# A change to a kernel

A Trainium2 kernel in raw Bass. Each change is traced through the code before it is run; then its result is given, and at the end why.

## The inputs

The reference program's inputs, by name, type and shape:

~~~text
x: float32 [12500, 32]
src: int32 [200000]
dst: int32 [200000]
edge_attr3_2x32: float32 [200000, 2, 32]
L0_gnn_W_l_in: float32 [64, 32]
L0_gnn_b_l_in: float32 [64]
L0_gnn_W_r_in: float32 [64, 32]
L0_gnn_W_l_out: float32 [32, 64]
L0_gnn_b_l_out: float32 [32]
L0_gnn_W_r_out: float32 [32, 64]
L1_gnn_W1: float32 [32, 32]
L1_gnn_b1: float32 [32]
L1_gnn_W2s: float32 [32, 64]
L1_gnn_b2s: float32 [64]
L1_gnn_W2d: float32 [32, 64]
L1_gnn_b2d: float32 [64]
L1_gnn_attn: float32 [1, 2, 32]
~~~

## The kernel

This version passes the check below. Parts that the changes do not touch are left out, as marked.

~~~python
import concourse.bass as bass
from concourse import mybir
from concourse.alu_op_type import AluOpType as ALU
from contextlib import ExitStack
F32 = mybir.dt.float32
I32 = mybir.dt.int32
BF16 = mybir.dt.bfloat16
F16 = mybir.dt.float16
ACT = mybir.ActivationFunctionType
AX = mybir.AxisListType
DVE_ENGINE = [mybir.EngineType.DVE]
SP_ENGINE = [mybir.EngineType.SP]
P = 128
HEAD = 4
K = 4
GROUP = P * K
WINDOW = 128
SLOTS = 4
SG = 2
ST = SG * K
IG = SLOTS * SG
F = 32
HID = 64
H = 2
ROW = HID + H
PART = 3
BEFORE = 3
# ... lines 28 to 33 left out
SCRATCH = 16432
CLAMPED = "set-up clamps the starts"
NOWHERE = 1 << 20
CLASSES = ((2, 64, 64), (3, 84, 42), (4, 64, 32), (5, 72, 24), (6, 63, 21), (7, 72, 18), (8, 80, 16), (9, 84, 14),
           (10, 96, 12), (11, 66, 11), (12, 50, 10), (13, 99, 9), (14, 18, 9), (14, 48, 8), (15, 64, 8))
FIRST_TILES = 912
HEAD_TILES = sum(tiles for _, tiles, _ in CLASSES)
WIDEST = max(span for span, _, _ in CLASSES)
ALL_HIGHS = 100
# ... lines 43 to 50 stand in the diff
def class_ranges():
    tile = 0
    for span, tiles, per_block in CLASSES:
        yield span, slice(tile, tile + tiles), pieces_of(span)
        tile += tiles
def piece_range(pieces):
    own = [tiles for _, tiles, n in class_ranges() if n == pieces]
    return slice(own[0].start, own[-1].stop)
class Head:
    def __init__(self):
        self.blocks, self.units, self.items = [], [], []
        tile = 0
        for span, tiles, per_block in CLASSES:
            pieces = pieces_of(span)
            size = span * ALL_HIGHS // pieces
# ... lines 66 to 82 left out
class Plan:
    def __init__(self, head, read, blocks):
        self.read, self.blocks = read, head.blocks[:blocks]
        self.first_unit = head.blocks[read]["first"]
        self.first_item = head.units[self.first_unit]["banks"][0][0]
        self.end_unit = head.blocks[blocks - 1]["end"]
        self.end_item = head.units[self.end_unit - 1]["banks"][1][0] + 1
        self.order, self.products, self.parts_at, self.window_at, self.add_at, self.units_at = [], {}, {}, {}, {}, {}
# ... lines 91 to 94 left out
        self.place = {b: j for j, b in enumerate(self.order)}
        self.steps = len(self.weight) + 8
        self.made_by, units = [], 0
        for step in range(self.steps + LEAD):
            units += len(self.units_at.get(step, ()))
            self.made_by.append(units)
    def counted(self, head, blocks):
        self.order = list(range(blocks))
        self.weight = [self.cost(head, u) for u in range(self.end_unit)]
        self.units_at = {u: [u] for u in range(self.end_unit)}
        for b in range(blocks):
            after = head.blocks[b]["end"]
            if b + 1 < blocks:
                length = head.blocks[b + 1]["end"] - head.blocks[b]["end"] - 2
            else:
                length = 4
            for i in range(length):
                self.products.setdefault(after + i, []).append((b, i, length))
            self.ends(b, after + length + 1)
        for step in range(len(self.weight)):
            for _, _, length in self.products.get(step, ()):
# ... lines 116 to 126 stand in the diff
                    at = begin + (u - first) * (step - 1 - begin) // (end - first)
                    self.units_at.setdefault(at, []).append(u)
                    self.weight[at] += self.cost(head, u)
                self.products.setdefault(step, []).append((b, 0, 1))
                self.weight[step] += 66.0 * ALL_HIGHS
# ... lines 132 to 142 stand in the diff
    def buffer(self, b):
        return b % 2 if not self.read else int(b >= self.read)
    def ends(self, b, after):
        self.parts_at.setdefault(after, []).append(b)
        self.window_at.setdefault(after + 1, []).append(b)
        self.add_at.setdefault(after + 2, []).append(b)
    def tiles(self, count):
        whole, at, adds, n, done = sum(self.weight), {}, {}, 0, 0
# ... lines 151 to 159 left out
def sizes(n_nodes, n_edges):
    iters = -(-n_edges // (GROUP * IG))
    groups = iters * IG
    rows = groups // K
# ... lines 164 to 169 left out
class Link:
    def __init__(self, engine, sem):
        self.engine, self.sem, self.count, self.base = engine, sem, 0, 0
    def __call__(self, instruction):
        instruction.then_inc(self.sem, 1)
        self.count += 1
        self.engine.wait_ge(self.sem, self.base + self.count)
    def iteration(self, i, per_iteration, before):
        self.base, self.count = i * per_iteration + before, 0
    def after(self, total):
        self.base, self.count = 0, total
def wide(ap, at, shape):
    return ap.unsqueeze(at).to_broadcast(shape)
def build(nc, x, src, dst, edge_attr, wl_in, bl_in, wr_in, wl_out, bl_out, wr_out,
          w1, b1, w2s, b2s, w2d, b2d, attn, out):
    N, E = x.shape[0], src.shape[0]
    IT, G, J, NCH = sizes(N, E)
    LONG = K * GROUP
    NK = NCH * K
# ... lines 189 to 200 left out
    with ExitStack() as whole:
        def sb(name, shape, dt=F32, ctx=whole):
            return ctx.enter_context(nc.sbuf_tensor(name, shape, dt))
# ... lines 204 to 209 left out
        def new_sem(ctx, name):
            sem = ctx.enter_context(nc.semaphore(name))
            spent.append(sem.num)
# ... lines 213 to 219 left out
        ident = sb("ident", [P, P])
        iota = sb("iota", [P, WINDOW])
# ... lines 222 to 232 left out
        table_a = sb("table_a", [P, NCH * GROUP])
        scratch = sb("scratch", [P, SCRATCH])
        nodes = sb("nodes", [P, NCH, K, F])
# ... lines 236 to 240 left out
        head = Head()
# ... lines 242 to 245 left out
        COUNTS = NK * P
        count_dram = nc.dram_tensor("count_scratch", (head.first_blocks, P, NK * P), BF16, kind="Internal").ap()
        head_win = sb("head_win", [1, HB], I32)
        head_rel = sb("head_rel", [P, HB])
        at = COUNTS
        head_key, at = scratch[:, at:at + HT], at + HT
        head_low, at = scratch[:, at:at + HT], at + HT
        count_up, at = scratch[:, at:at + WIDEST * NK // 2].bitcast(F16), at + WIDEST * NK // 2
        sums, at = scratch[:, at:at + 2 * F].rearrange("p (w f) -> p w f", w=2), at + 2 * F
        places, at = scratch[:, at:at + 2 * WINDOW].rearrange("p (w q) -> p w q", w=2), at + 2 * WINDOW
        lows, at = scratch[:, at:at + RING * P].bitcast(BF16).rearrange("p (i w q) -> p i w q", i=RING, w=2), at + RING * P
        assert at <= SCRATCH
        flat_rest = rest[:, :, :, :].rearrange("p c k f -> p (c k) f")
# ... lines 259 to 264 left out
        BIG_W = 2 * F + 2 * ROW
        w_big, add_big = (nodes[:, :, :, :].rearrange("p c k f -> p (c k f)")[:, i * BIG_W:(i + 1) * BIG_W]
                          for i in range(2))
        with ExitStack() as ctx:
# ... lines 269 to 297 left out
            ps_s = ctx.enter_context(nc.psum_tensor("ps_starts", [P, 2, 512], F32))
# ... lines 299 to 340 left out
            turned = new_sem(ctx, "turned")
# ... lines 342 to 464 left out
            def _(dve):
# ... lines 466 to 522 left out
                for span, tiles, per_block in CLASSES:
# ... lines 524 to 526 left out
                    placed = dve.tensor_scalar(head_win_f[:, b:b + blocks], starts[:, ::per_block], float(N), None,
# ... lines 528 to 538 left out
                dve.tensor_copy(head_win[:, :], head_win_f[:, :]).then_inc(limits_ready, 1)
                for pieces in (2, 4):
                    own = piece_range(pieces)
# ... lines 542 to 554 left out
                for pieces in (1, 2, 4):
                    own = piece_range(pieces)
# ... lines 557 to 576 left out
                for i, (span, tiles, per_block) in enumerate(CLASSES):
                    blocks = tiles // per_block
                    columns = head_rel[0:per_block * span, b:b + blocks]
# ... lines 580 to 612 left out
            def _(pe):
                def turn(v):
# ... lines 615 to 625 left out
                    t.then_inc(turned, 1)
# ... lines 627 to 661 left out
                pe.transpose(ps_w[0:HID, 2, HID:HID + F], w_rows[0:F, 2, :], ident[0:F, 0:F]).then_inc(w_turned, 1)
# ... lines 663 to 666 left out
                pe.transpose(ps_b[0:1, 0:P], worst[:, :], ident[:, :]).then_inc(bad_turned, 1)
# ... lines 668 to 673 left out
        def segment_sum_pass(tag, table_dram, values, carry, plan, store):
# ... lines 675 to 678 left out
            read = plan.read
# ... lines 680 to 682 left out
            with ExitStack() as ctx:
                counts = scratch[:, 0:COUNTS].bitcast(BF16).rearrange("p (w a q) -> p w a q", w=2, a=NK)
                ring = e_tab[:, :, :, :].rearrange("p g k h -> p (g k h)").bitcast(BF16)
                cells = ring[:, 0:RING * WIDEST * NK].rearrange("p (i q) -> p i q", i=RING)
                ps_c = [ctx.enter_context(nc.psum_tensor(f"{tag}_ps_c{i}", [P, 2, 512], F32)) for i in range(3)]
                ps_d = ctx.enter_context(nc.psum_tensor(f"{tag}_ps_d", [P, 512], F32))
                ps_s = ctx.enter_context(nc.psum_tensor(f"{tag}_ps_s", [P, 512], F32))
                sem = lambda n: new_sem(ctx, f"{tag}_{n}")
                gathered = by_slot[tag]
                def slot_sums(i, g):
                    return ps_s[i % 2 * F:(i % 2 + 1) * F, g * WINDOW:(g + 1) * WINDOW]
# ... lines 694 to 709 stand in the diff
                    for i in range(EARLY if store else 0, slots):
                        s = i % SLOTS
                        if i >= SLOTS:
                            pool.wait_ge(summed, i - SLOTS + 1)
                        pool.sem_inc(opened, 1)
                        for t in range(real_tiles(n0 + i)):
                            g, k = (n0 + i) * SG + t // K, t % K
                            pool.indirect_dma_start(
                                out=gath[:, s, t, 0:F], out_offset=None, in_=table_dram,
                                in_offset=bass.IndirectOffsetOnAxis(ap=src_idx[:, g, k:k + 1], axis=0),
                            ).then_inc(gathered[s], 16)
                @block.sync
                def _(sp):
                    for b in range(len(plan.blocks) if store else 0):
                        sp.wait_ge(kept, kept_before(b))
                        sp.dma_start(count_dram[b, :, :], counts[:, b % 2, :, :].rearrange("p a q -> p (a q)"))\
# ... lines 726 to 741 stand in the diff
                        for part in range(3):
                            for h, rows in enumerate(halves):
                                if part:
                                    act.wait_ge(less, (part - 1) * len(halves) + h + 1)
                                act.activation(parts[:, rows, part * F:(part + 1) * F], values[:, rows, :], ACT.Copy)\
                                   .then_inc(cut, 1)
                    def lend_onehot(i):
                        if i >= 2:
                            act.wait_ge(summed, i - 1)
                        for t in range(ST):
                            g, k = (n0 + i) * SG + t // K, t % K
                            far = act.activation(onehot[:, i % 2, t, :], iota[:, :], ACT.Square,
                                                 bias=dst_rel[:, g, k:k + 1], scale=-1.0)
                        far.then_inc(distant, 1)
                        act.wait_ge(distant, i + 1)
                        act.activation(onehot[:, i % 2, :, :], onehot[:, i % 2, :, :], ACT.Relu,
                                       bias=unit_col[:, 0:1], scale=-2.0).then_inc(lent_ready, 1)
                    def keep(u):
                        unit = head.units[plan.first_unit + u]
# ... lines 761 to 767 stand in the diff
                        elif not read:
                            act.wait_ge(padded, 1)
                        act.wait_ge(counted, u + 1)
                        if unit["pieces"] == 1:
                            to = counts[:, w, :, unit["column"]:unit["column"] + 2 * d]\
                                .rearrange("p a (h d) -> p h a d", h=2)
                        else:
                            to = counts[:, w, unit["highs"], unit["column"]:unit["column"] + d]\
                                .rearrange("p (h a) d -> p h a d", h=2)
                        act.activation(to, ps_c[u % pairs][:, :, 0:q].rearrange("p h (d a) -> p h a d", d=d),
                                       ACT.Copy).then_inc(kept, 1)
                    if store:
                        act.activation(parts[:, :, 0:F], values, ACT.Copy).then_inc(cut, 1)
# ... lines 781 to 786 stand in the diff
                            act.activation(parts[:, :, part * F:(part + 1) * F], carry, ACT.Copy).then_inc(cut, 1)
                        c, odd = divmod(step - TURN, APART)
                        if store and 0 <= c < NCH and not odd:
                            act.wait_ge(turned, c + 1)
                            act.activation(table_a[3 * F:4 * F, c * GROUP:(c + 1) * GROUP]
                                           .rearrange("f (p k) -> f k p", k=K),
                                           ps_s[3 * F:4 * F, :].rearrange("f (k p) -> f k p", k=K), ACT.Identity,
                                           bias=b_out[3 * F:4 * F, 0:1])\
                               .then_inc(placed, 1)
# ... lines 796 to 801 left out
                def _(pe):
                    def count(step):
                        for at in plan.units_at.get(step, ()):
                            unit, u = head.units[at], at - plan.first_unit
                            q = unit["size"]
                            pe.wait_ge(cells_made, unit["banks"][1][0] + 1 - plan.first_item)
                            if u >= pairs:
                                pe.wait_ge(kept, u - pairs + 1)
                            for h, (item, i, at) in enumerate(unit["banks"]):
                                m = pe.matmul(ps_c[u % pairs][:, h, 0:q], lows[:, item % RING, i, :],
                                              cells[:, item % RING, at:at + q], start=True, stop=True)
                            m.then_inc(counted, 1)
                    for step in range(plan.steps):
                        if store:
                            count(step)
                        c, odd = divmod(step - TURN + 2, APART)
                        if store and 0 <= c < NCH and not odd:
                            if c:
                                pe.wait_ge(placed, c)
                            for k in range(K):
# ... lines 822 to 847 stand in the diff
                            columns, j = head.blocks[b]["columns"], plan.place[b]
# ... lines 849 to 855 stand in the diff
                                if i < lent:
                                    pe.wait_ge(lent_ready, i + 1)
                                else:
                                    pe.wait_ge(onehot_ready, i - lent + 1)
                                if i >= 2:
                                    pe.wait_ge(tail_added, (i - 1) * SG)
                                pe.wait_ge(gathered[i % SLOTS], (i // SLOTS * ST + real_tiles(n0 + i)) * 16)
                            m = pe.matmul(slot_sums(i, t // K), gath[:, i % SLOTS, t, 0:F],
                                          onehot[:, i % 2, t, :], start=(t % K == 0), stop=(t % K == K - 1))
                            if t == ST - 1:
                                m.then_inc(summed, 1)
                @block.vector
                def _(dve):
                    def make_onehot(i):
                        if i >= 2:
                            dve.wait_ge(summed, i - 1)
                        dve.tensor_tensor(
                            onehot[:, i % 2, :, :], wide(iota[:, :], 1, [P, ST, WINDOW]),
                            wide(dst_rel[:, (n0 + i) * SG:(n0 + i + 1) * SG, :].rearrange("p g k -> p (g k)"), 2,
                                 [P, ST, WINDOW]), ALU.is_equal).then_inc(onehot_ready, 1)
                    def make_cells(n):
                        item = head.items[n]
                        if n - RING >= plan.first_item:
                            dve.wait_ge(counted, head.items[n - RING]["last"] + 1 - plan.first_unit)
                        first, both = item["tiles"][0], len(item["tiles"])
                        for i, tile in enumerate(item["tiles"]):
                            width = item["span"] * NK
                            d = dve.tensor_scalar(cells[:, n % RING, i * width:(i + 1) * width], count_up[:, 0:width],
                                                  head_key[:, tile:tile + 1], None, ALU.is_equal)
                        if both == 2:
                            d = dve.tensor_tensor(lows[:, n % RING, :, :], wide(count_up[:, 0:P], 1, [P, 2, P]),
                                                  wide(head_low[:, first:first + 2], 2, [P, 2, P]), ALU.is_equal)
                        else:
# ... lines 889 to 894 stand in the diff
                    for part in range(0 if store else 2):
                        for h, rows in enumerate(halves):
# ... lines 897 to 903 stand in the diff
                        while made < plan.end_item and head.items[made]["first"] < (
                                plan.first_unit + plan.made_by[step + LEAD]):
                            make_cells(made)
                            made += 1
                        if store and step in (1, 5):
                            dve.wait_ge(cut, step // 4 + 1)
# ... lines 910 to 915 stand in the diff
                            if j >= 2:
                                dve.wait_ge(windowed, j - 1)
                            columns = head.blocks[b]["columns"]
                            dve.tensor_scalar(places[0:columns, j % 2, :], iota[0:columns, :],
                                              head_rel[0:columns, b:b + 1], None, ALU.is_equal)
                            dve.tensor_reduce(sums[0:columns, j % 2, :], product_of(j)[0:columns, :]
                                              .rearrange("p (w f) -> p f w", w=3), AX.X, ALU.add).then_inc(summed_up, 1)
                        for b in plan.add_at.get(step, ()):
                            first = nc.values_load_multi_w_load_instructions(
                                head_win[0:1, b:b + 1], engines=DVE_ENGINE, min_val=0, max_val=N,
                                skip_runtime_bounds_check_because=CLAMPED)[1][0]
                            dve.wait_ge(windowed, plan.place[b] + 1)
                            if plan.place[b]:
# ... lines 929 to 936 stand in the diff
                                make_onehot(i + 1)
                        for i in adds.get(step, ()):
                            if i % SLOTS == 0:
                                last = min(G, (n0 + i + SLOTS) * SG)
                                starts = nc.values_load_multi_w_load_instructions(
                                    win[0:1, (n0 + i) * SG:last], engines=DVE_ENGINE, min_val=0, max_val=N,
                                    skip_runtime_bounds_check_because=CLAMPED)[1]
                            dve.wait_ge(summed, i + 1)
                            for g in range(SG):
                                if not store and tails_added:
                                    dve.wait_ge(tail_added, tails_added)
                                elif i >= 2 or g:
# ... lines 949 to 954 stand in the diff
        general_e = e_tab[:, BEFORE:BEFORE + G, :, :]
        NB = NK
        SLOT = SG * GROUP
        nc_general = {"min_val": 0, "max_val": 1}
        def only_if_general(engine):
            return engine.If(engine.value_load(general[0:1, 0:1], **nc_general) != 0)
        def done(engine, instruction, sem, count):
            instruction.then_inc(sem, 1)
            engine.wait_ge(sem, count)
        def general_sum(tag, rows, table, slots, fill, cleared):
            with ExitStack() as ctx:
# ... lines 966 to 968 left out
                zeroed, begun, dst_in, asked, onehot_ready, summed, added, stepped = map(sem, (
# ... lines 970 to 979 left out
                def _(sp):
                    def body(n, left):
                        sp.wait_ge(asked, n + 1)
                        sp.dma_start(rel[:, :], dcol_dram[:, bass.ds(n * ST, ST)]).then_inc(dst_in, 16)
# ... lines 984 to 997 left out
                def _(pe):
                    def body(n, left):
                        pe.wait_ge(programs["filled"], (n + 1) * programs["signals"])
                        pe.sem_inc(begun, 1)
                        with pe.Fori(0, NB) as b:
                            pe.wait_ge(onehot_ready, n * NB + b + 1)
# ... lines 1004 to 1006 left out
                            m.then_inc(summed, 1)
                    over(pe, body)
                @block.vector
                def _(dve):
                    with only_if_general(dve):
                        done(dve, dve.memset(table[0:cleared, :], 0.0), zeroed, 1)
                    def body(n, left):
                        programs["vector"](dve, n)
                        dve.wait_ge(dst_in, (n + 1) * 16)
                        dve.sem_inc(begun, 1)
                        with dve.Fori(0, NB) as b:
                            step = n * NB + b + 1
                            dve.tensor_tensor(onehot[:, 0, :, :], wide(iota[:, :], 1, [P, ST, WINDOW]),
                                              wide(rel[:, :], 2, [P, ST, WINDOW]), ALU.is_equal)\
                               .then_inc(onehot_ready, 1)
                            dve.wait_ge(summed, step)
# ... lines 1023 to 1029 left out
        def gathering(tag, table_dram, width):
            gathered = alone[tag]
            def fill(ctx, asked):
# ... lines 1033 to 1035 left out
                def on_gpsimd(pool, n):
                    pool.wait_ge(asked, n + 1)
                    pool.sem_inc(opened, 1)
# ... lines 1039 to 1046 left out
        def general_scores():
            gathered = alone["scores"]
            with ExitStack() as ctx:
                near = sb("general_dst", [P, ST], F32, ctx)
                sem = lambda n: new_sem(ctx, f"ge_{n}")
                asked, dst_in, indices, opened, link_sem, scored, stored = map(sem, (
# ... lines 1053 to 1055 left out
                def _(sp):
                    with only_if_general(sp):
                        with sp.Fori(0, NS) as n:
                            sp.wait_ge(asked, n + 1)
                            sp.dma_start(near[:, :], dcol_dram[:, bass.ds(n * ST, ST)]).then_inc(dst_in, 16)
# ... lines 1061 to 1065 left out
                def _(pool):
                    with only_if_general(pool):
                        with pool.Fori(0, NS) as n:
                            pool.wait_ge(indices, n + 1)
                            pool.sem_inc(opened, 1)
# ... lines 1071 to 1098 left out
        def general_softmax():
            with ExitStack() as ctx:
# ... lines 1101 to 1109 left out
                number_in, link_sem, stats_ready, stored, begun = map(
# ... lines 1111 to 1137 left out
                def _(pool):
                    with only_if_general(pool):
                        pool.iota(idx_buf[:, 0, 0:1], [[0, 1]], base=0, channel_multiplier=1).then_inc(number_in, 1)
                @block.vector
                def _(dve):
                    link = Link(dve, link_sem)
                    with only_if_general(dve):
# ... lines 1145 to 1148 left out
                        for which, s in enumerate(passes):
                            with dve.Fori(0, J) as q:
# ... lines 1151 to 1154 left out
                                with dve.Fori(0, NB) as b:
# ... lines 1156 to 1161 left out
                                    sums = stats[:, bass.ds(b, 1), H:2 * H].rearrange("p b h -> p (b h)")
# ... lines 1163 to 1171 left out
                        sums = stats[:, :, H:2 * H]
# ... lines 1173 to 1175 left out
        def messages():
            gathered = alone["messages"]
            def fill(ctx, asked):
                near = sb("general_near", [P, ST], F32, ctx)
                exps = sb("general_exps", [P, ST, H], F32, ctx)
                weight = sb("general_weight", [P, ST, H], F32, ctx)
# ... lines 1182 to 1188 left out
                def on_sync(sp, n, left):
                    sp.dma_start(near[:, :], dcol_dram[:, bass.ds(n * ST, ST)]).then_inc(near_in, 16)
                    for g in range(SG):
                        parts = min(P, max(0, left - g * GROUP) // K)
# ... lines 1193 to 1243 left out
        parts = sb("parts", [P, NK, 3 * F], BF16, early)
        segment_sum_pass("sum_x", x, flat_nodes, flat_rest, Plan(head, 0, head.first_blocks), True)
        general_sum("all_x", F, table_a, E, gathering("all_x", x, F), 3 * F)
        with ExitStack() as ctx:
            at, y_sb = 0, flat_rest
            columns, at = scratch[0:F + 1, at:at + BIG_W], at + BIG_W
# ... lines 1250 to 1395 left out
        with ExitStack() as ctx:
# ... lines 1397 to 1407 left out
            firsts = scratch[0:J + 1, LONG:LONG + K]
            placed = scratch[0:J + 1, LONG + K:LONG + K + LONG // 2].bitcast(F16)
# ... lines 1410 to 1500 left out
        AGROUPS = 64
        assert PART * IG + BEFORE <= SROWS and IT > PART + 3
        with ExitStack() as ctx:
            def take(at, *shape):
                size = 1
# ... lines 1506 to 1536 left out
            weight = sb("weight", [P, SLOTS, ST * H], F32, ctx)
            bias = sb("bias", [P, SLOTS, ST * H], F32, ctx)
            total = sb("total", [P, SLOTS, ST * H], F32, ctx)
            ends = sb("ends", [P, 4], F32, ctx)
# ... lines 1541 to 1549 left out
            ps_s = ctx.enter_context(nc.psum_tensor("ps_s", [P, K, P], F32))
            ps_r = ctx.enter_context(nc.psum_tensor("ps_r", [P, 512], F32))
            def sem(n):
                return new_sem(ctx, f"e_{n}")
            gathered = by_slot["scores"]
            fd_loaded = [sem(f"fd_loaded{s}") for s in range(SLOTS)]
            onehot_ready, opened = sem("onehot_ready"), sem("opened")
# ... lines 1557 to 1563 left out
            loaded = [sem(f"loaded{s}") for s in range(SLOTS)]
            (multiplied, top_ready, bias_ready, exp_done, sum_ready, rec_ready, msg_ready, oh_msg_ready, summed,
             added) = map(sem, ("multiplied", "top_ready", "bias_ready", "exp_done", "sum_ready", "rec_ready",
                                "msg_ready", "oh_msg_ready", "summed", "added"))
            centred, scaled, distant = sem("centred"), sem("scaled"), sem("distant")
# ... lines 1569 to 1610 left out
            def stretches(part):
                lo = part * PART * IG - (SG if part else 0)
                hi = min(G, (part + 1) * PART * IG)
                cut = min(hi, (lo // AGROUPS + 1) * AGROUPS)
# ... lines 1615 to 1630 left out
            def _(sp):
# ... lines 1632 to 1646 left out
                def before(it, messages=True):
                    if not isinstance(it, tuple):
                        starts[:] = nc.values_load_multi_w_load_instructions(
                            win[0:1, bass.ds(it * IG, IG)], engines=SP_ENGINE, min_val=0, max_val=N,
                            skip_runtime_bounds_check_because=CLAMPED)[1]
# ... lines 1652 to 2137 left out
def kernel(**inputs):
# ... lines 2139 to 2143 left out
    for name in _INS:
        a = np.ascontiguousarray(inputs[name])
        arrays[f"in_{name}"] = a
        args.append(nc.dram_tensor(f"in_{name}", a.shape, mybir.dt.from_np(a.dtype), kind="ExternalInput").ap())
# ... lines 2148 to 2150 left out
~~~

## The check

Each version is built for the chip and then run in the instruction-level simulator with its race detector on. The run must end, and the outputs must be finite and agree with the reference within bounds. A version can fail by a data race, a semaphore race, a deadlock, NaN or inf, wrong values, a read of memory that it has not written, or a refusal by the build. The simulator fills memory that was never written with NaN and refuses most reads of bytes that still belong to an earlier tile.

## Change 1, to the kernel above

~~~diff
--- before.py
+++ after.py
@@ -43,8 +43,10 @@
 BANK = 512
 RING = 4
 LEAD = 2
-QUARTERS = 4
-SHARES = 2 * QUARTERS
+TOGETHER = 4
+HIGHS = 10
+PIECES = ALL_HIGHS // HIGHS
+HELD_PIECES = 4
 EARLY = SLOTS
 def pieces_of(span):
     return next(n for n in (1, 2, 4) if span * ALL_HIGHS // n <= BANK)
@@ -116,11 +118,19 @@
                 self.weight[step] += 66.0 * ALL_HIGHS / length
     def mixed(self, head, blocks):
         own = blocks - self.read
-        self.weight = [66.0 * ALL_HIGHS / SHARES] * (SHARES * self.read) + [0.0]
+        self.groups = [list(range(b, min(b + TOGETHER, self.read))) for b in range(0, self.read, TOGETHER)]
+        count = len(self.groups)
+        self.weight, self.pieces_at = [], {}
+        self.copy_at, self.turn_at, self.spread_at, self.windows_at, self.adds_at = {}, {}, {}, {}, {}
+        for r, group in enumerate(self.groups):
+            for i in range(PIECES):
+                self.pieces_at[len(self.weight)] = (r, i)
+                self.weight.append(HIGHS * (P * len(group) / 2.4 + 10.0))
+        self.weight.append(0.0)
         begin, c = 0, 0
-        for r in range(self.read + 1):
-            step = r * SHARES
-            if c < own and (c + 1) * self.read <= r * own:
+        for r in range(count + 1):
+            step = r * PIECES
+            while c < own and (c + 1) * count <= r * own:
                 b = self.read + c
                 first, end = head.blocks[b]["first"], head.blocks[b]["end"]
                 for u in range(first, end):
@@ -132,11 +142,10 @@
                 self.order.append(b)
                 self.ends(b, step + 1)
                 begin, c = step, c + 1
-            if r < self.read:
-                for i in range(SHARES):
-                    self.products.setdefault(step + i, []).append((r, i, SHARES))
-                self.order.append(r)
-                self.ends(r, step + SHARES)
+            if r < count:
+                for table, later in ((self.copy_at, 0), (self.turn_at, 1), (self.spread_at, 2), (self.windows_at, 3),
+                                     (self.adds_at, 4)):
+                    table[step + PIECES + later] = r
         assert c == own
     def cost(self, head, u):
         return 2 * (head.units[u]["size"] / 2.4 + 20.0)
@@ -694,16 +703,42 @@
                 def place_of(i):
                     return slice(i % 2 * F, (i % 2 + 1) * F) if store else slice(2 * F, 3 * F)
                 def product_of(j):
-                    return ps_c[2][:, 0, 0:3 * F] if read and j % 2 else ps_d[:, 0:3 * F]
+                    return ps_c[2][:, 1, 0:3 * F] if read else ps_d[:, 0:3 * F]
+                def group_product(r):
+                    return (ps_c[2][:, 0, :] if r % 2 else ps_d[:, :])[0:3 * F, 0:len(plan.groups[r]) * P]
+                def window_of(i=None):
+                    if i is None:
+                        return ps_s[0:F, 2 * WINDOW:3 * WINDOW] if read else ps_s[2 * F:3 * F, 0:WINDOW]
+                    return ps_s[2 * F:3 * F, i * WINDOW:(i + 1) * WINDOW]
+                def piece_of(n):
+                    q = n % HELD_PIECES
+                    size = TOGETHER * HIGHS * P
+                    held = counts[:, 0, :, :].rearrange("p a q -> p (a q)")[:, q * size:(q + 1) * size] if q < 2 else more[q - 2]
+                    blocks = len(plan.groups[n // PIECES])
+                    return held[:, 0:blocks * HIGHS * P].rearrange("p (b a q) -> p b a q", b=blocks, q=P)
                 opened, padded, cells_made, counted, kept, cut, less, multiplied, summed_up, windowed, \
-                    head_added, onehot_ready, summed, tail_added, turned, placed, quarter_used, distant, lent_ready = map(sem, (
+                    head_added, onehot_ready, summed, tail_added, turned, placed, distant, lent_ready = map(sem, (
                         "opened", "padded", "cells_made", "counted", "kept", "cut", "less", "multiplied",
                         "summed_up", "windowed", "head_added", "onehot_ready", "summed", "tail_added", "turned", "placed",
-                        "quarter_used", "distant", "lent_ready"))
+                        "distant", "lent_ready"))
                 stored = [sem("stored0"), last_stored]
                 halves = [slice(i * NK // 2, (i + 1) * NK // 2) for i in range(2)]
                 cuts = 3 if store else 3 * len(halves)
-                loaded = [sem(f"loaded{q}") for q in range(QUARTERS)]
+                loaded = [sem(f"loaded{q}") for q in range(HELD_PIECES)]
+                piece_used, group_done, group_copied, group_turned, group_spread, group_windowed, group_added, \
+                    stack_made = map(sem, ("piece_used", "group_done", "group_copied", "group_turned", "group_spread",
+                                           "group_windowed", "group_added", "stack_made"))
+                if read:
+                    size = TOGETHER * HIGHS * P // 2
+                    more = [nodes[:, :, :, :].rearrange("p c k f -> p (c k f)")[:, 2 * BIG_W:2 * BIG_W + size].bitcast(BF16),
+                            flat_rest.rearrange("p a f -> p (a f)")[:, 0:size].bitcast(BF16)]
+                    at = TOGETHER * HIGHS * P
+                    assert at + TOGETHER * (P + WINDOW + F) + F <= COUNTS // 2
+                    feature_rows, at = scratch[0:3 * F, at:at + TOGETHER * P], at + TOGETHER * P
+                    group_places, at = scratch[:, at:at + TOGETHER * WINDOW].rearrange("p (b q) -> p b q", q=WINDOW), at + TOGETHER * WINDOW
+                    group_sums, at = scratch[:, at:at + TOGETHER * F].rearrange("p (b f) -> p b f", f=F), at + TOGETHER * F
+                    stack = scratch[0:3 * F, at:at + F]
+                    group_ps = ps_c[2][:, 1, P:P + TOGETHER * F].rearrange("p (b f) -> p b f", f=F)
                 block = ctx.enter_context(nc.Block())
                 @block.gpsimd
                 def _(pool):
@@ -726,16 +761,16 @@
                           .then_inc(stored[b % 2], 16)
                     if store:
                         sp.wait_ge(stored[0], (len(plan.blocks) + 1) // 2 * 16)
-                    for b in range(read):
-                        for i in range(QUARTERS):
-                            if b and i == QUARTERS - 1:
-                                sp.wait_ge(multiplied, plan.place[b - 1] + 1)
-                            elif b:
-                                sp.wait_ge(quarter_used, (b - 1) * (QUARTERS - 1) + i + 1)
-                            rows = slice(NK * i // QUARTERS, NK * (i + 1) // QUARTERS)
-                            sp.dma_start(counts[:, 0, rows, :].rearrange("p a q -> p (a q)"),
-                                         count_dram[b, :, rows.start * P:rows.stop * P])\
-                              .then_inc(loaded[i], 16)
+                    for n in range(len(plan.groups) * PIECES if read else 0):
+                        r, i = divmod(n, PIECES)
+                        group, rows = plan.groups[r], slice(i * HIGHS * P, (i + 1) * HIGHS * P)
+                        if n >= HELD_PIECES:
+                            sp.wait_ge(piece_used, n - HELD_PIECES + 1)
+                        elif n == 3:
+                            sp.wait_ge(cut, cuts)
+                        sp.dma_start(piece_of(n).rearrange("p b a q -> p b (a q)"),
+                                     count_dram[group[0]:group[-1] + 1, :, rows].rearrange("b p q -> p b q"))\
+                          .then_inc(loaded[n % HELD_PIECES], 16)
                 @block.scalar
                 def _(act):
                     if not store:
@@ -761,7 +796,7 @@
                         b, q, d = unit["block"], unit["size"], unit["span"]
                         w = plan.buffer(b)
                         if read and b > read:
-                            act.wait_ge(multiplied, plan.place[b - 1] + 1)
+                            act.wait_ge(multiplied, plan.place[b])
                         elif not read and b >= 2:
                             act.wait_ge(multiplied, b - 1)
                             act.wait_ge(stored[w], b // 2 * 16)
@@ -781,6 +816,13 @@
                     for i in range(min(lent, 1)):
                         lend_onehot(i)
                     for step in range(plan.steps):
+                        if read and step in plan.copy_at:
+                            r = plan.copy_at[step]
+                            act.wait_ge(group_done, r + 1)
+                            if r:
+                                act.wait_ge(group_turned, r)
+                            act.activation(feature_rows[:, 0:len(plan.groups[r]) * P], group_product(r), ACT.Copy)\
+                               .then_inc(group_copied, 1)
                         if store and step in (4, 8):
                             act.wait_ge(less, step // 4)
                             part = step // 4
@@ -822,26 +864,58 @@
                                 m = pe.matmul(ps_s[3 * F:4 * F, k * P:(k + 1) * P], values[:, c * K + k, :], ident[:, :],
                                               start=True, stop=True)
                             m.then_inc(turned, 1)
+                        if read and step in plan.turn_at:
+                            r = plan.turn_at[step]
+                            pe.wait_ge(group_copied, r + 1)
+                            if r:
+                                pe.wait_ge(group_spread, r)
+                            else:
+                                pe.wait_ge(stack_made, 3)
+                            for i, b in enumerate(plan.groups[r]):
+                                m = pe.matmul(group_ps[:, i, :], feature_rows[:, i * P:(i + 1) * P], stack[:, :],
+                                              start=True, stop=True)
+                            m.then_inc(group_turned, 1)
+                        if read and step in plan.windows_at:
+                            r = plan.windows_at[step]
+                            pe.wait_ge(group_spread, r + 1)
+                            if r:
+                                pe.wait_ge(group_added, sum(map(len, plan.groups[:r])))
+                            for i, b in enumerate(plan.groups[r]):
+                                columns = head.blocks[b]["columns"]
+                                m = pe.matmul(window_of(i), group_sums[0:columns, i, :], group_places[0:columns, i, :],
+                                              start=True, stop=True)
+                            m.then_inc(group_windowed, 1)
+                        if read and step in plan.pieces_at:
+                            r, i = plan.pieces_at[step]
+                            n = r * PIECES + i
+                            pe.wait_ge(loaded[n % HELD_PIECES], n // HELD_PIECES * 16 + 16)
+                            if n == 0:
+                                pe.wait_ge(cut, cuts)
+                            if i == 0 and r >= 2:
+                                pe.wait_ge(group_copied, r - 1)
+                            for a in range(HIGHS):
+                                m = pe.matmul(group_product(r).rearrange("p (b q) -> p b q", q=P),
+                                              parts[:, i * HIGHS + a, :], piece_of(n)[:, :, a, :],
+                                              start=(i == 0 and a == 0), stop=(i == PIECES - 1 and a == HIGHS - 1))
+                            m.then_inc(piece_used, 1)
+                        if read and step - 1 in plan.pieces_at and plan.pieces_at[step - 1][1] == PIECES - 1:
+                            r = plan.pieces_at[step - 1][0]
+                            pe.wait_ge(piece_used, (r + 1) * PIECES)
+                            pe.sem_inc(group_done, 1)
                         for b, i, length in plan.products.get(step, ()):
                             j = plan.place[b]
                             if i == 0:
                                 if b >= read:
                                     pe.wait_ge(kept, kept_before(b))
-                                if j == 0:
+                                if store and j == 0:
                                     pe.wait_ge(cut, cuts)
-                                if read and j >= 2:
-                                    pe.wait_ge(summed_up, j - 1)
-                                elif not read and j:
+                                if j:
                                     pe.wait_ge(summed_up, j)
-                            if b < read and i % 2 == 0:
-                                pe.wait_ge(loaded[i // 2], b * 16 + 16)
                             for a in range(NK * i // length, NK * (i + 1) // length):
                                 m = pe.matmul(product_of(j), counts[:, plan.buffer(b), a, :], parts[:, a, :],
                                               start=(a == 0), stop=(a == NK - 1))
                             if i == length - 1:
                                 m.then_inc(multiplied, 1)
-                            elif b < read and i % 2:
-                                m.then_inc(quarter_used, 1)
                         if not store:
                             count(step)
                         for b in plan.window_at.get(step, ()):
@@ -849,7 +923,7 @@
                             pe.wait_ge(summed_up, j + 1)
                             if j >= 1:
                                 pe.wait_ge(head_added, j)
-                            pe.matmul(ps_s[2 * F:3 * F, 0:WINDOW], sums[0:columns, j % 2, :], places[0:columns, j % 2, :],
+                            pe.matmul(window_of(), sums[0:columns, j % 2, :], places[0:columns, j % 2, :],
                                       start=True, stop=True).then_inc(windowed, 1)
                         for i, t in taken.get(step, ()):
                             if t == 0:
@@ -889,6 +963,12 @@
                             d = dve.tensor_scalar(lows[:, n % RING, 0, :], count_up[:, 0:P],
                                                   head_low[:, first:first + 1], None, ALU.is_equal)
                         d.then_inc(cells_made, 1)
+                    if read:
+                        dve.tensor_copy(stack[:, :], ident[0:3 * F, 0:F]).then_inc(stack_made, 1)
+                        for i in (1, 2):
+                            dve.wait_ge(stack_made, i)
+                            dve.tensor_tensor(stack[:, :], stack[:, :], ident[0:3 * F, i * F:(i + 1) * F], ALU.add)\
+                               .then_inc(stack_made, 1)
                     if not read:
                         unused = scratch[:, 0:COUNTS].rearrange("p (c q) -> p c q", q=P // 2)
                         dve.memset(unused[:, :, 56:], 0.0).then_inc(padded, 1)
@@ -897,7 +977,7 @@
                             dve.wait_ge(cut, part * len(halves) + h + 1)
                             dve.tensor_tensor(values[:, rows, :], values[:, rows, :],
                                               parts[:, rows, part * F:(part + 1) * F], ALU.subtract).then_inc(less, 1)
-                    made, starts, heads_added, tails_added = plan.first_item, [], 0, 0
+                    made, starts, heads_added, tails_added, groups_added = plan.first_item, [], 0, 0, 0
                     if not lent:
                         make_onehot(0)
                     for step in range(plan.steps):
@@ -910,6 +990,34 @@
                             part = step // 4
                             dve.tensor_tensor(carry, values if part == 0 else carry,
                                               parts[:, :, part * F:(part + 1) * F], ALU.subtract).then_inc(less, 1)
+                        if read and step in plan.spread_at:
+                            r = plan.spread_at[step]
+                            dve.wait_ge(group_turned, r + 1)
+                            if r:
+                                dve.wait_ge(group_windowed, r)
+                            for i, b in enumerate(plan.groups[r]):
+                                dve.tensor_scalar(group_places[:, i, :], iota[:, :], head_rel[:, b:b + 1], None,
+                                                  ALU.is_equal)
+                            blocks = len(plan.groups[r])
+                            dve.tensor_copy(group_sums[:, 0:blocks, :], group_ps[:, 0:blocks, :])\
+                               .then_inc(group_spread, 1)
+                        if read and step in plan.adds_at:
+                            r = plan.adds_at[step]
+                            group = plan.groups[r]
+                            firsts = nc.values_load_multi_w_load_instructions(
+                                head_win[0:1, group[0]:group[-1] + 1], engines=DVE_ENGINE, min_val=0, max_val=N,
+                                skip_runtime_bounds_check_because=CLAMPED)[1]
+                            dve.wait_ge(group_windowed, r + 1)
+                            if tails_added:
+                                dve.wait_ge(tail_added, tails_added)
+                            if heads_added:
+                                dve.wait_ge(head_added, heads_added)
+                            for i, b in enumerate(group):
+                                if groups_added:
+                                    dve.wait_ge(group_added, groups_added)
+                                to = table_a[2 * F:3 * F, bass.ds(firsts[i], WINDOW)]
+                                dve.tensor_tensor(to, to, window_of(i), ALU.add).then_inc(group_added, 1)
+                                groups_added += 1
                         for b in plan.parts_at.get(step, ()):
                             j = plan.place[b]
                             dve.wait_ge(multiplied, j + 1)
@@ -929,8 +1037,10 @@
                                 dve.wait_ge(head_added, plan.place[b])
                             if not store and tails_added:
                                 dve.wait_ge(tail_added, tails_added)
+                            if groups_added:
+                                dve.wait_ge(group_added, groups_added)
                             to = table_a[2 * F:3 * F, bass.ds(first, WINDOW)]
-                            dve.tensor_tensor(to, to, ps_s[2 * F:3 * F, 0:WINDOW], ALU.add).then_inc(head_added, 1)
+                            dve.tensor_tensor(to, to, window_of(), ALU.add).then_inc(head_added, 1)
                             heads_added += 1
                         for i, t in taken.get(step, ()):
                             if t == 0 and lent <= i + 1 < slots:
@@ -949,6 +1059,8 @@
                                     dve.wait_ge(tail_added, i * SG + g if g else (i - 1) * SG)
                                 if not store and heads_added:
                                     dve.wait_ge(head_added, heads_added)
+                                if groups_added:
+                                    dve.wait_ge(group_added, groups_added)
                                 to = table_a[place_of(i), bass.ds(starts[i % SLOTS * SG + g], WINDOW)]
                                 dve.tensor_tensor(to, to, slot_sums(i, g), ALU.add).then_inc(tail_added, 1)
                                 tails_added += 1
~~~

### Trace

1. Hunks in order.
- Constants: `TOGETHER = 4`, `HIGHS = 10`, `PIECES = 10`, `HELD_PIECES = 4` replace `QUARTERS` and `SHARES`.
- `mixed`: read blocks go in groups of four, ten steps each, and leave `order` and `products`; `if` becomes `while`.
- `mixed` end: `copy_at`, `turn_at`, `spread_at`, `windows_at`, `adds_at` at `step + PIECES + 0..4`.
- Views: `product_of` moves to `ps_c[2][:, 1]`; new `group_product`, `window_of`, `piece_of`, `more`, `feature_rows`, `group_places`, `group_sums`, `stack`, `group_ps`; eight new semaphores.
- Sync: piece loads on `loaded[n % 4]`.
- Scalar `keep`: `multiplied` threshold rewritten.
- Scalar: copy of `group_product(r)` to `feature_rows`.
- Tensor: turn, window and piece matmuls, `group_done`; `cut` wait limited to `store`; `summed_up` wait is `j`.
- Tensor: head window goes to `window_of()`.
- Vector: `stack` built; `groups_added`; spread and add stages.
- Vector: head and tail adds wait on `group_added`.

2. Space. `slot_sums` and the loop `range(NK * i // length, ...)` give no value of `NK`; `PIECES * HIGHS = ALL_HIGHS = 100` fixes the assumed `NK = 100`, so `COUNTS = 12800` words and `counts[:, 0]` is words 0 to 6399. Pieces 0 and 1 take 2 × 5120 bf16 = words 0 to 5119. `feature_rows` 5120 to 5631, `group_places` to 6143, `group_sums` to 6271, `stack` to 6303; the assert reads 6304 <= 6400. `nodes` holds 3200 words; `more[0]` is 392 to 2951 with `BIG_W = 196`, clear of `w_big` and `add_big`. `more[1]` is words 0 to 2559 of 3200. All fit.

3. Reuse of `rest` and `nodes`. `y_sb = flat_rest` suggests `values` of the read pass lies under `more[1]`. Load `n == 3` waits `cut >= cuts = 6`. The last copies of each half wait `less >= (part - 1) * 2 + h + 1`, so `cut = 6` follows all four subtractions and all reads of `values`. Load `n == 2` into `nodes` has no wait; no printed line of the read branch touches `nodes` or `carry`, and the second call of `segment_sum_pass` is left out.

4. Piece ring. Load 4 waits `piece_used >= 1`, the last matmul of piece 0; load 13 (slot 1) waits `piece_used >= 10`, piece 9, also slot 1. Tensor waits `loaded[1] >= 13 // 4 * 16 + 16 = 64`, the fourth load of that slot. One DMA per semaphore is in flight, as the Trainium skill, DMA: Bandwidth & Descriptors, demands. Closed by `sp.wait_ge(piece_used, n - HELD_PIECES + 1)`.

5. `group_done`. `pe.sem_inc(group_done, 1)` is not attached to a matmul, but `pe.wait_ge(piece_used, (r + 1) * PIECES)` stands directly before it, and `piece_used` rides on the last matmul. It fires at step `10r + 10`, the step of `copy_at`. For the last group the step exists because `steps = len(weight) + 8` covers `+ 4`.

6. Group product banks. Even groups use `ps_d`, odd ones `ps_c[2][:, 0]`; 96 partitions × 512 fp32 is one bank. Group 2 starts after `group_copied >= 1`, the scalar read of group 0. `start=True` comes only at `i == 0 and a == 0`. In the read pass `product_of` no longer uses `ps_d`; `count` uses `ps_c[u % pairs]`, and `pairs` is left out, the old code already holding `ps_c[2]` for products.

7. Bank `ps_c[2][:, 1]`: own product in columns 0 to 95, `group_ps` in columns 128 to 255, all quadrants. Can two engines meet there? The Trainium skill, PSUM — Partial Sum Buffer, states that two engines in one bank and quadrant collide even on disjoint columns, and that `first_mm` clears the bits of the whole bank. Own products are placed at `step = 10r` with `length = 1`, a whole group inside one step, so no turn matmul splits the accumulation. Take an own block `j` at step 10r, r >= 1. Tensor: product at 10r, turn of group r−1 at 10r + 1. Vector: `tensor_reduce` of `product_of(j)` at `parts_at` 10r + 1, after `multiplied >= j + 1`. The turn matmul waits `group_copied >= r` and `group_spread >= r - 1` (or `stack_made >= 3`).

8. Does any of those waits follow `summed_up = j + 1`? `group_spread = r - 1` is raised at vector step 10r − 8, before the reduce. `group_copied = r` comes from scalar step 10r, after `group_done`; scalar's earlier waits are `counted`, `multiplied`, `cut`-side `less`, `summed`, `distant` and `group_turned`, all raised by work before this reduce. Tensor waits `summed_up >= j + 1` only at `window_at`, step 10r + 2, after the turn. So the turn write into columns 128 to 255 and the vector read of columns 0 to 95 are unordered in one bank.

9. Is the case reached? At `r = 0` the test `(c + 1) * count <= 0` is false for `count >= 1`, so every own block lands at r >= 1, and `turn_at[10r + 1] = r - 1` exists for each such r up to `count`. `assert c == own` forces all own blocks into these steps. It is reached whenever `own >= 1`, which `self.first_unit = head.blocks[read]["first"]` with the unit range implies; the value of `blocks` is left out. Timing: `multiplied` rises before `group_done` in the same step, so the reduce may well end before scalar's copy of 512 columns ends; the order is likely in time but no semaphore gives it.

10. The opposite direction in that bank. Vector reads `group_ps` at 10r + 12; the next own product at 10r + 20 follows tensor's `wait_ge(group_spread, r + 1)` at 10r + 13. That side is ordered.

11. Bank `ps_s`. Own window is now partitions 0 to 31, columns 256 to 383; `slot_sums(i, g)` for even `i` uses partitions 0 to 31, columns 0 to 255: same bank and quadrant. The window matmul waits `summed_up >= j + 1` and `head_added >= j`, neither covering a tail add issued after the reduce. The head add reading it may overlap tail matmuls of an even slot, which wait only `tail_added >= (i - 1) * SG`. A second bank conflict is possible, and a window `start=True` between `t % K == 0` and `t % K == 3` of an even slot would clear that group's bits; both depend on `taken`, whose lines are left out. Group windows sit alone in partitions 64 to 95, guarded by `group_added` and `group_windowed`.

12. Remaining places. `stack` chains through `stack_made` 1, 2, 3, giving `stack[p, f] = 1` where `p % 32 == f`, which sums the three parts. Turn operands are both fp32. `feature_rows` rewrite waits `group_turned >= r`; `group_sums` rewrite waits `group_windowed >= r`. `place[b]` equals `place[b - 1] + 1` now that `order` holds own blocks alone. The dropped `cut` wait for `j == 0` is covered by `n == 0` at step 0. Adds to `table_a[2 * F:3 * F]` wait on all three counters. With several own blocks in one step and a single `counts[:, 1]`, `keep` of the second waits `multiplied >= 1` while its `count` comes after the products of step `begin`; tensor's second product waits `summed_up >= 1`, which vector raises one step later without needing tensor progress beyond it, unless `make_cells` blocks on `counted`, already raised.

13. Weighing. No certain deadlock or build refusal appears in the printed lines. First stands the unordered pair of steps 7 to 9 in bank `ps_c[2][:, 1]`; next the possible conflict in quadrant 0 of `ps_s`, which could also corrupt sums. The forecast is a PSUM bank conflict reported as a data race.

Verdict before the run: it fails with a data race (chance of passing: 30 in 100).

### Result

The version failed with a data race.

~~~text
PsumBankConflict: PSUM bank conflict (core 0): PE WRITE(sum_y_ps_c2) and the earlier DVE READ(sum_y_ps_c2) both use PSUM bank 5, partitions 0-31, and nothing orders them: the earlier instruction is DVE instruction #2331 and engine PE is only synchronized with DVE instructions through #2323.
Prior Instruction I-32352 : DVE TensorReduce out=[dt.float32@scratch_set+15598:[[16432, 112], [1, 32]]] in=[dt.float32@sum_y_ps_c2_set+512:[[1024, 112], [1, 32], [32, 3]]] op=AluOpType.add axis=AxisListType.X  update:S[sum_y_summed_up]++1
Current Instruction I-27651 :  PE Matmult wait:S[sum_y_group_spread]>=1 out=[dt.float32@sum_y_ps_c2_set+640:[[1024, 128], [1, 32]]] in=[dt.float32@scratch_set+6272:[[16432, 96], [1, 32]], dt.float32@scratch_set+5120:[[16432, 96], [1, 128]]] start_tensor_calc=True stop_tensor_calc=True tile_size=(128, 128) tile_position=(0, 0) 
~~~

## Trying a fix

Steps 7 to 9 found it: bank 5 is `ps_c[2][:, 1]`; DVE #2331 is the 112-partition reduce, and PE, synchronized through #2323, is the turn with `group_spread` >= 1, so r = 1. It needs `summed_up`. Step 11's `ps_s` overlap is mended by moving the own window to partitions 96-127.

~~~diff
--- before.py
+++ after.py
@@ -709,5 +709,5 @@
                 def window_of(i=None):
                     if i is None:
-                        return ps_s[0:F, 2 * WINDOW:3 * WINDOW] if read else ps_s[2 * F:3 * F, 0:WINDOW]
+                        return ps_s[3 * F:4 * F, 0:WINDOW] if read else ps_s[2 * F:3 * F, 0:WINDOW]
                     return ps_s[2 * F:3 * F, i * WINDOW:(i + 1) * WINDOW]
                 def piece_of(n):
@@ -868,4 +868,7 @@
                             r = plan.turn_at[step]
                             pe.wait_ge(group_copied, r + 1)
+                            own = sum(len(begun) for at, begun in plan.products.items() if at < step)
+                            if own:
+                                pe.wait_ge(summed_up, own)
                             if r:
                                 pe.wait_ge(group_spread, r)
~~~

The turn now follows every reduce of an own product issued earlier. Partitions 96 to 127 of `ps_s` are used by printed lines only under `store`, so the own window meets no slot sum. The new wait stands before `count(step)`, while vector makes cells two steps ahead; the previous block's units are likely counted by then, so a deadlock is unlikely. Left-out lines of `tiles` and later work after this pass remain the risk. Chance of passing: 80 in 100.

The patched version passed the check.

The run confirms that the turn's new wait orders the reported pair, and that it brings no deadlock in the simulator; the patched version was not run on a chip. The patch cures the fault. Moving the own window to partitions 96 to 127 removes step 11's shared quadrant, but no run tested that hunk alone. The forecast's "likely counted" rested on left-out lines.

## Why change 1 failed

The Trainium skill, PSUM — Partial Sum Buffer, states the rule: two engines must be ordered within one bank and quadrant, even on disjoint columns.

Before the change only product matmuls wrote the reduced banks (`pairs` is left out and taken to keep `count` off `ps_c[2]`), with each reuse behind a `summed_up` wait.

A chip is harmed when the two overlap: the page reports status 1004 and wrong data for the reader.

The trace in hindsight. Steps 7 and 8 decided it and named the reported pair.

Step 8, "only at `window_at`": the next own product waits for the same value through `pe.wait_ge(summed_up, j)`, also after the turn.

Step 9, "`multiplied` rises before `group_done`": reversed. `pe.sem_inc(group_done, 1)` precedes the `plan.products` loop, so the copy can finish during the product, and overlap is likelier than stated.

Step 12, several own blocks in one step: it missed `pe.wait_ge(kept, kept_before(b))`. The second block's first unit lands at that same step, and `count(step)` follows the `plan.products` loop, so the second product would likely wait for a count issued after it (`kept_before` is left out). The patched version keeps the `while` loop and ends, so the case is likely not reached.

Step 2 assumed `NK = 100`; the message's `scratch` offsets for the turn's operands match its layout, and 12800 + 2 × 1024 + 750 = 15598 matches `sums`. Step 9's doubt about `own` is settled by the reported reduce. Steps 3, 6 and 11 rested on left-out lines (`values`, `pairs`, `taken`). No run shows step 11's `ps_s` conflict.

Step 11, "which wait only `tail_added`": the printed tail matmuls also wait for `lent_ready` or `onehot_ready`, and for `gathered`. Vector raises `onehot_ready`, but whether the tail matmuls of this pass wait for it at all depends on `lent`, whose line is left out.

To carry over. When a change puts a new matmul output in spare columns of a PSUM bank that another engine reads, list every access by bank and quadrant, and find the semaphore wait that orders each TensorE write against each such read, in both directions.
